# A change to a kernel

A Trainium2 kernel in raw Bass. Each change is traced through the code before it is run; then its result is given, and at the end why.

## The inputs

From the reference program:

~~~python
kernel_name = 'mk_dlrm_tower_d1_rec_r8_3c10ce'
~~~

The reference program's inputs, by name, type and shape:

~~~text
dense_ctx: float32 [2048, 16]
ids: int32 [2048, 39]
tbl_0: float32 [1000, 64]
tbl_1: float32 [12500, 64]
tbl_2: float32 [125000, 64]
tbl_3: float32 [12500, 64]
tbl_4: float32 [1000, 64]
tbl_5: float32 [1250, 64]
tbl_6: float32 [1250, 64]
tbl_7: float32 [125000, 64]
tbl_8: float32 [1250, 64]
tbl_9: float32 [12500, 64]
tbl_10: float32 [125000, 64]
tbl_11: float32 [1000, 64]
tbl_12: float32 [12500, 64]
tbl_13: float32 [12500, 64]
tbl_14: float32 [12500, 64]
tbl_15: float32 [1000, 64]
tbl_16: float32 [1250, 64]
tbl_17: float32 [1000, 64]
tbl_18: float32 [1000, 64]
tbl_19: float32 [12500, 64]
tbl_20: float32 [1000, 64]
tbl_21: float32 [1000, 64]
tbl_22: float32 [12500, 64]
tbl_23: float32 [1000, 64]
tbl_24: float32 [1000, 64]
tbl_25: float32 [1250, 64]
tbl_26: float32 [1000, 64]
tbl_27: float32 [1250, 64]
tbl_28: float32 [1000, 64]
tbl_29: float32 [1250, 64]
tbl_30: float32 [1000, 64]
tbl_31: float32 [1000, 64]
tbl_32: float32 [1000, 64]
tbl_33: float32 [1000, 64]
tbl_34: float32 [1250, 64]
tbl_35: float32 [1000, 64]
tbl_36: float32 [1000, 64]
tbl_37: float32 [1000, 64]
tbl_38: float32 [1000, 64]
W_top1: float32 [757, 512]
b_top1: float32 [512]
W_top2: float32 [512, 256]
b_top2: float32 [256]
W_top3: float32 [256, 1]
~~~

## The kernel

This version passes the check below. Lines that stand in the diff are not repeated here, as marked.

~~~python
import concourse.bass as bass
from concourse import mybir
from contextlib import ExitStack
VOCABS = [1000, 12500, 125000, 12500, 1000, 1250, 1250, 125000, 1250, 12500, 125000, 1000, 12500,
          12500, 12500, 1000, 1250, 1000, 1000, 12500, 1000, 1000, 12500, 1000, 1000, 1250, 1000,
          1250, 1000, 1250, 1000, 1000, 1000, 1000, 1250, 1000, 1000, 1000, 1000]
BATCH = 2048
DIM = 64
P = 128
NF = len(VOCABS)
NPAIR = NF * (NF - 1) // 2
NDENSE = 16
H1, H2 = 512, 256
R = 32
KINDS = [dict(vocab=1000, q=32, fpg=4), dict(vocab=1250, q=40, fpg=3)]
A_FIELDS = [f for f, v in enumerate(VOCABS) if v == 1000]
B_FIELDS = [f for f, v in enumerate(VOCABS) if v == 1250]
SMALL = A_FIELDS + B_FIELDS
NS = len(SMALL)
GROUPS = []
for fields, kind in ((A_FIELDS, KINDS[0]), (B_FIELDS, KINDS[1])):
    for first in range(0, len(fields), kind["fpg"]):
        n = min(kind["fpg"], len(fields) - first)
        GROUPS.append((kind["q"], n, len(fields) * 0 + first + (0 if kind is KINDS[0] else len(A_FIELDS)),
                       n * kind["q"]))
NG = len(GROUPS)
NGA = sum(g[0] == 32 for g in GROUPS)
MEDIUM = [f for f, v in enumerate(VOCABS) if v == 12500]
MR, MQ = 100, 125
DENSE_MEDIUM = MEDIUM[:1]
GATHERED = MEDIUM[1:] + [f for f, v in enumerate(VOCABS) if v == 125000]
NGAT = len(GATHERED)
ORDER = SMALL + DENSE_MEDIUM + GATHERED
NL = NS + 1
POS = {f: i for i, f in enumerate(ORDER)}
TILES = BATCH // P
# ... lines 37 to 48 stand in the diff
          c_field, c_part, c_pow2, c_onehot, c_select, c_ident, y_out):
    fp32, bf16, fp16, i32 = mybir.dt.float32, mybir.dt.bfloat16, mybir.dt.float16, mybir.dt.int32
    u32 = mybir.dt.uint32
    ALU = mybir.AluOpType
    ACT = mybir.ActivationFunctionType
    AX = mybir.AxisListType
    ctx = ExitStack()
    with ctx:
        def sb(name, shape, dt):
            return ctx.enter_context(nc.sbuf_tensor(name, shape, dt))
        def sem(name):
            return ctx.enter_context(nc.semaphore(name))
        ids_s = sb("ids_s", [P, TILES, NF], i32)
        ids_f = sb("ids_f", [NL, BATCH], i32)
# ... lines 63 to 69 stand in the diff
        mrows = sb("mrows", [MQ, MR * DIM], fp32)
        sums = sb("sums", [P, NG * R + MR], fp32)
# ... lines 72 to 87 stand in the diff
        s_parts = sb("s_parts", [SK, CHUNK], bf16)
        rowv = sb("rowv", [P, 2, CHUNK], fp32)
        z = sb("z", [P, KC - 1, CHUNK], fp32)
        zlast = sb("zlast", [LAST_K, BATCH], fp32)
        w1_s = sb("w1_s", [P, KC, H1], fp32)
        w2_s = sb("w2_s", [P, H1 // P, H2], fp32)
        w3_s = sb("w3_s", [P, H2 // P], fp32)
        b1_s = sb("b1_s", [P, H1 // P], fp32)
        b2_s = sb("b2_s", [P, H2 // P], fp32)
        h1_s = sb("h1_s", [P, H1 // P, CHUNK], fp32)
# ... lines 98 to 105 stand in the diff
        ld_part = sem("ld_part")
        ld_pow2 = sem("ld_pow2")
        ld_onehot = sem("ld_onehot")
        ld_select = sem("ld_select")
        ld_ident = sem("ld_ident")
        ld_rows = [sem(f"ld_rows{g}") for g in range(NG)]
        ld_mrows = [sem(f"ld_mrows{i}") for i in range(2)]
        ld_w = sem("ld_w")
        ld_dense = sem("ld_dense")
        quot_clear = sem("quot_clear")
        sums_clear = sem("sums_clear")
        prep = sem("prep")
        quot_ready = sem("quot_ready")
        bcast_ready = sem("bcast_ready")
        hot_ready = sem("hot_ready")
        mhot_ready = sem("mhot_ready")
        blocks_ready = sem("blocks_ready")
        looked_mm = sem("looked_mm")
# ... lines 124 to 135 stand in the diff
        cut_b_ready = sem("cut_b_ready")
        parts_ready = sem("parts_ready")
        select_ready = sem("select_ready")
        rowv_ready = sem("rowv_ready")
        z_ready = sem("z_ready")
        h1_ready = sem("h1_ready")
        h1_relu = sem("h1_relu")
        h2_ready = sem("h2_ready")
        h2_relu = sem("h2_relu")
        y_ready = sem("y_ready")
        y_copied = sem("y_copied")
# ... lines 147 to 153 stand in the diff
        def _(sp):
            nc.sync.sem_inc(y_stored, 16)
            sp.dma_start(ids_f[:, :], ids_field).then_inc(ld_ids, 16)
# ... lines 157 to 172 stand in the diff
        def _(pool):
            pool.wait_ge(ld_ids_s, 16)
            with nc.gpsimd.Fori(0, CHUNKS // SLOTS) as it:
                for s in range(SLOTS):
                    pool.wait_ge(grows_used[s], it + 1)
                    nc.gpsimd.tensor_copy(
                        index[:, s, :, :], ids_s[:, bass.ds(it * (SLOTS * TPC) + s * TPC, TPC), NL:NF]
                    ).then_inc(index_ready, 1)
                    pool.wait_ge(index_ready, s + 1)
                    for t in range(TPC):
                        for j in range(NGAT):
                            nc.gpsimd.indirect_dma_start(
                                out=grows[:, s, t, j, :], out_offset=None, in_=gathered[j],
                                in_offset=bass.IndirectOffsetOnAxis(ap=index[:, s, t, j:j + 1].bitcast(u32), axis=0),
                            ).then_inc(gathered_in[s], 16)
                nc.gpsimd.sem_clear(index_ready)
# ... lines 189 to 240 stand in the diff
            def link(ins):
                chain[0] += 1
                ins.then_inc(prep, 1)
                dve.wait_ge(prep, chain[0])
# ... lines 245 to 376 stand in the diff
                        pe.wait_ge(hot_ready, b * NG + 1)
                    elif g >= 7:
                        pe.wait_ge(hot_ready, b * NG + g - 5)
                    nc.tensor.matmul(ps[0:used, g % 7, :], onehot_w[:, g, 0:used], quot[:, bass.ds(b * 512, 512)],
                                     start=True, stop=True).then_inc(bcast_ready, 1)
                pe.wait_ge(mhot_ready, b + 1)
                nc.tensor.matmul(ps[0:MQ, 7, :], onehot_w[:, NG, 0:MQ], quot[:, bass.ds(b * 512, 512)],
                                 start=True, stop=True).then_inc(bcast_ready, 1)
# ... lines 385 to 457 stand in the diff
    import concourse.bacc as bacc
    from concourse.bass_utils import run_bass_kernel_spmd
    f32 = np.float32
    arrays = {}
    ids = np.ascontiguousarray(inputs["ids"])[:, ORDER]
    arrays["ids_sample"] = np.ascontiguousarray(ids.reshape(TILES, P, NF).transpose(1, 0, 2))
    arrays["ids_field"] = np.ascontiguousarray(ids[:, :NL].T)
    def filled(f, rows):
        table = np.asarray(inputs[f"tbl_{f}"])
        return np.concatenate([table, table[:rows - table.shape[0]]]).reshape(-1, R * DIM)
    arrays["rows_a"] = np.concatenate([filled(f, 32 * R) for f in A_FIELDS]).reshape(NGA, P, R * DIM)
    arrays["rows_b"] = np.concatenate([filled(f, 40 * R) for f in B_FIELDS])
    arrays["medium"] = np.asarray(inputs[f"tbl_{DENSE_MEDIUM[0]}"]).reshape(MQ, MR * DIM)
    for j, f in enumerate(GATHERED):
        arrays[f"gathered_{j}"] = np.asarray(inputs[f"tbl_{f}"])
    arrays["dense_t"] = np.ascontiguousarray(np.asarray(inputs["dense_ctx"]).T)
    arrays["w1"] = np.asarray(inputs["W_top1"])
    arrays["b1"] = np.ascontiguousarray(np.asarray(inputs["b_top1"]).reshape(H1 // P, P).T)
    arrays["w2"] = np.asarray(inputs["W_top2"])
    arrays["b2"] = np.ascontiguousarray(np.asarray(inputs["b_top2"]).reshape(H2 // P, P).T)
    arrays["w3"] = np.ascontiguousarray(np.asarray(inputs["W_top3"]).reshape(H2 // P, P).T)
    c_field = np.zeros((NL, 2), f32)
    c_field[:, 0], c_field[:, 1] = (R - 1) / 2, 1 / R
    c_field[NS:, 0], c_field[NS:, 1] = (MR - 1) / 2, 1 / MR
    part = np.arange(P)
    c_part = np.zeros((P, 12), f32)
    c_part[:, 0] = part
    for k in range(4):
        c_part[:, 1 + k] = part // 32 == k
    for k in range(3):
# ... lines 488 to 501 stand in the diff
    for n, (i, j) in enumerate(zip(rows, cols)):
        c_select[:, POS[i], 0, n] = 1
        c_select[:, POS[j], 1, n] = 1
    arrays["c_field"], arrays["c_part"], arrays["c_pow2"], arrays["c_onehot"] = c_field, c_part, c_pow2, c_onehot
    arrays["c_select"] = c_select.reshape(SK, 2, KC * P).astype(ml_dtypes.bfloat16)
    arrays["c_ident"] = np.eye(P, dtype=f32)
    nc = bacc.Bacc("TRN2", target_bir_lowering=False, num_devices=1)
    ap = {n: nc.dram_tensor(n, a.shape, mybir.dt.from_np(a.dtype), kind="ExternalInput").ap() for n, a in arrays.items()}
    y = nc.dram_tensor("y_out", (1, BATCH), mybir.dt.float32, kind="ExternalOutput").ap()
    tower(nc, ap["ids_sample"], ap["ids_field"], ap["rows_a"], ap["rows_b"], ap["medium"],
          [ap[f"gathered_{j}"] for j in range(NGAT)], ap["dense_t"], ap["w1"], ap["b1"], ap["w2"], ap["b2"],
          ap["w3"], ap["c_field"], ap["c_part"], ap["c_pow2"], ap["c_onehot"], ap["c_select"], ap["c_ident"], y)
    r = run_bass_kernel_spmd(nc, [arrays], core_ids=[0])
    return r.results[0]["y_out"].reshape(BATCH, 1)
~~~

## The check

Each version is built for the chip and then run in the instruction-level simulator with its race detector on. The run must end, and the outputs must be finite and agree with the reference within bounds. A version can fail by a data race, a semaphore race, a deadlock, NaN or inf, wrong values, a read of memory that it has not written, or a refusal by the build. The simulator fills memory that was never written with NaN and refuses most reads of bytes that still belong to an earlier tile.

## Change 1, to the kernel above

~~~diff
--- before.py
+++ after.py
@@ -37,12 +37,13 @@
 CHUNK = 256
 TPC = CHUNK // P
 CHUNKS = BATCH // CHUNK
-SLOTS = 4
+SLOTS = 2
 RING = 4
 KC = (NPAIR + NDENSE + P - 1) // P
 LAST_PAIRS = NPAIR - (KC - 1) * P
 LAST_K = LAST_PAIRS + NDENSE
 PARTS = 3
+QK = 64 + NS
 SK = PARTS * NF
 ROUND = 12582912.0
 def tower(nc, ids_sample, ids_field, rows_a, rows_b, medium, gathered, dense_t, w1, b1, w2, b2, w3,
@@ -63,7 +64,7 @@
         field_c = sb("field_c", [NL, 2], fp32)
         part_c = sb("part_c", [P, 12], fp32)
         pow2 = sb("pow2", [P, 7], i32)
-        onehot_w = sb("onehot_w", [65, NG + 1, P], fp16)
+        onehot_w = sb("onehot_w", [QK, NG + 1, P], fp16)
         select_w = sb("select_w", [SK, 2, KC * P], bf16)
         ident = sb("ident", [P, P], fp32)
         rows = sb("rows", [P, RING, R * DIM], fp32)
@@ -72,16 +73,16 @@
         rest = sb("rest", [P, NG * R + MR], fp32)
         sum_parts = sb("sum_parts", [P, PARTS, NG * R + MR], bf16)
         blocks = sb("blocks", [P, PARTS, NG, P], bf16)
-        quot = sb("quot", [65, BATCH], fp16)
+        quot = sb("quot", [QK, BATCH], fp16)
         hot = sb("hot", [P, NG + 1, BATCH], bf16)
         mquot = sb("mquot", [P, 2, TILES], fp32)
         mlow = sb("mlow", [P, TILES], i32)
-        bits = sb("bits", [P, 2, 2, NS, 5], i32)
-        mbits = sb("mbits", [P, 2, 2, 7], i32)
-        looked = sb("looked", [P, TILES, NL], fp32)
+        bits = sb("bits", [P, NS, 5], i32)
+        mbits = sb("mbits", [P, 7], i32)
         index = sb("index", [P, SLOTS, TPC, NGAT], i32)
         grows = sb("grows", [P, SLOTS, TPC, NGAT, DIM], fp32)
         s_all = sb("s_all", [P, TPC, PARTS, NF], fp32)
+        gsums = sb("gsums", [P, TPC, NGAT], fp32)
         cut_a = sb("cut_a", [SK, CHUNK], bf16)
         rest_a = sb("rest_a", [SK, CHUNK], fp32)
         cut_b = sb("cut_b", [SK, CHUNK], bf16)
@@ -98,8 +99,10 @@
         h2_s = sb("h2_s", [P, H2 // P, CHUNK], fp32)
         y_s = sb("y_s", [1, CHUNK], fp32)
         ps = ctx.enter_context(nc.psum_tensor("ps", [P, 8, 512], fp32))
-        X = [ps[:, 4 * s:4 * s + 4, :].rearrange("p (t b) n -> p t (b n)", t=2) for s in range(2)]
-        B_ROW, B_COL, B_SUM, B_H2 = 4, 5, 6, 7
+        X = ps[:, 0:2, :].rearrange("p b n -> p (b n)")
+        B_H1, B_ROW, B_COL, B_SUM, B_H2 = 2, 4, 5, 6, 7
+        def h1_ps(m):
+            return ps[:, B_H1 + m // 2, m % 2 * CHUNK:(m % 2 + 1) * CHUNK]
         ld_ids = sem("ld_ids")
         ld_ids_s = sem("ld_ids_s")
         ld_field = sem("ld_field")
@@ -124,12 +127,12 @@
         bits_ready = sem("bits_ready")
         small_step = sem("small_step")
         medium_step = sem("medium_step")
-        looked_ready = [sem(f"looked_ready{u}") for u in range(2)]
+        picked = sem("picked")
         index_ready = sem("index_ready")
         gathered_in = [sem(f"gathered_in{s}") for s in range(SLOTS)]
         grows_used = [sem(f"grows_used{s}") for s in range(SLOTS)]
         rows_used = sem("rows_used")
-        s_ready = sem("s_ready")
+        sums_in = sem("sums_in")
         st_ready = sem("st_ready")
         cut_a_ready = sem("cut_a_ready")
         rest_a_ready = sem("rest_a_ready")
@@ -147,7 +150,7 @@
         y_stored = sem("y_stored")
         NW = 7
         QB = BATCH // 512
-        PAIRS = TILES // 2
+        M1, M2 = H1 // P, H2 // P
         NZ = (KC + 1) // 2
         block = ctx.enter_context(nc.Block())
         @block.sync
@@ -157,16 +160,33 @@
             sp.dma_start(field_c[:, :], c_field).then_inc(ld_field, 16)
             sp.dma_start(onehot_w[:, :, :], c_onehot).then_inc(ld_onehot, 16)
             sp.dma_start(part_c[:, :], c_part).then_inc(ld_part, 16)
-            for g, (q, n, first, used) in enumerate(GROUPS):
-                src = rows_a[g, :, :] if q == 32 else rows_b[(first - len(A_FIELDS)) * q:(first - len(A_FIELDS) + n) * q, :]
+            def load_group(g):
+                q, n, first, used = GROUPS[g]
+                at = (first - len(A_FIELDS)) * q
+                src = rows_a[g, :, :] if g < NGA else rows_b[at:at + used, :]
                 if g >= RING:
                     sp.wait_ge(rows_used, g - RING + 1)
                 sp.dma_start(rows[0:used, g % RING, :], src).then_inc(ld_rows[g], 16)
+            for g in range(RING):
+                load_group(g)
             half = MR // 2 * DIM
             for i in range(2):
-                sp.dma_start(mrows[:, i * half:(i + 1) * half], medium[:, i * half:(i + 1) * half]).then_inc(ld_mrows[i], 16)
+                sp.dma_start(mrows[:, i * half:(i + 1) * half],
+                             medium[:, i * half:(i + 1) * half]).then_inc(ld_mrows[i], 16)
+            for g in range(RING, NG):
+                load_group(g)
+            sp.dma_start(ident[:, :], c_ident).then_inc(ld_ident, 16)
+            sp.dma_start(select_w[:, :, :], c_select).then_inc(ld_select, 16)
+            sp.dma_start(zlast[LAST_PAIRS:LAST_K, :], dense_t).then_inc(ld_w, 16)
+            sp.dma_start(b1_s[:, :], b1).then_inc(ld_w, 16)
+            sp.dma_start(b2_s[:, :], b2).then_inc(ld_w, 16)
+            sp.dma_start(w3_s[:, :], w3).then_inc(ld_w, 16)
+            sp.dma_start(w1_s[:, 0:KC - 1, :],
+                         w1[0:(KC - 1) * P, :].rearrange("(c p) n -> p c n", p=P)).then_inc(ld_w, 16)
+            sp.dma_start(w1_s[0:LAST_K, KC - 1, :], w1[(KC - 1) * P:NPAIR + NDENSE, :]).then_inc(ld_w, 16)
+            sp.dma_start(w2_s[:, :, :], w2.rearrange("(c p) n -> p c n", p=P)).then_inc(ld_w, 16)
             with nc.sync.Fori(0, CHUNKS) as c:
-                sp.wait_ge(y_copied, c + 2)
+                sp.wait_ge(y_copied, c + 1)
                 sp.dma_start(y_out[:, bass.ds(c * CHUNK, CHUNK)], y_s[:, :]).then_inc(y_stored, 16)
             sp.wait_ge(y_stored, 16 * CHUNKS + 16)
         @block.gpsimd
@@ -189,52 +209,52 @@
         @block.scalar
         def _(act):
             nc.scalar.sem_inc(hot_ready, 1)
-            nc.scalar.sem_inc(y_copied, 1)
             act.dma_start(ids_s[:, :, :], ids_sample).then_inc(ld_ids_s, 16)
             act.dma_start(pow2[:, :], c_pow2).then_inc(ld_pow2, 16)
-            act.dma_start(ident[:, :], c_ident).then_inc(ld_ident, 16)
-            act.dma_start(select_w[:, :, :], c_select).then_inc(ld_select, 16)
-            act.dma_start(w1_s[:, 0:KC - 1, :], w1[0:(KC - 1) * P, :].rearrange("(c p) n -> p c n", p=P)).then_inc(ld_w, 16)
-            act.dma_start(w1_s[0:LAST_K, KC - 1, :], w1[(KC - 1) * P:NPAIR + NDENSE, :]).then_inc(ld_w, 16)
-            act.dma_start(w2_s[:, :, :], w2.rearrange("(c p) n -> p c n", p=P)).then_inc(ld_w, 16)
-            act.dma_start(w3_s[:, :], w3).then_inc(ld_w, 16)
-            act.dma_start(b1_s[:, :], b1).then_inc(ld_w, 16)
-            act.dma_start(b2_s[:, :], b2).then_inc(ld_w, 16)
-            act.dma_start(zlast[LAST_PAIRS:LAST_K, :], dense_t).then_inc(ld_w, 16)
+            act.wait_ge(ld_part, 16)
             with nc.scalar.Fori(0, QB) as b:
                 for g, (q, n, first, used) in enumerate(GROUPS):
                     act.wait_ge(bcast_ready, b * (NG + 1) + g + 1)
-                    nc.scalar.activation(hot[0:used, g, bass.ds(b * 512, 512)], ps[0:used, g % 7, :],
-                                         ACT.Relu).then_inc(hot_ready, 1)
+                    nc.scalar.activation(hot[0:used, g, bass.ds(b * 512, 512)], ps[0:used, g % 7, :], ACT.Relu,
+                                         bias=part_c[0:used, 10:11] if g < NGA else part_c[0:used, 11:12]
+                                         ).then_inc(hot_ready, 1)
             act.wait_ge(ld_w, 16 * NW)
-            with nc.scalar.Fori(0, CHUNKS) as c:
-                act.wait_ge(st_ready, c + 2)
+            def cut(c):
+                act.wait_ge(st_ready, c + 1)
                 nc.scalar.activation(cut_a[:, :], ps[0:SK, B_SUM, 0:CHUNK], ACT.Copy).then_inc(cut_a_ready, 1)
                 act.wait_ge(rest_a_ready, c + 1)
                 nc.scalar.activation(cut_b[:, :], rest_a[:, :], ACT.Copy).then_inc(cut_b_ready, 1)
-                for k in range(NZ):
-                    act.wait_ge(select_ready, c * NZ + k + 1)
-                    if k > 0:
-                        act.wait_ge(z_ready, c * NZ + k)
-                    if k < NZ - 1:
-                        nc.scalar.activation(rowv[:, :, :], ps[:, B_ROW, :].rearrange("p (a n) -> p a n", a=2),
-                                             ACT.Copy).then_inc(rowv_ready, 2)
-                    else:
-                        nc.scalar.activation(rowv[:, 0, :], ps[:, B_ROW, 0:CHUNK], ACT.Copy).then_inc(rowv_ready, 1)
-                        nc.scalar.activation(rowv[0:LAST_PAIRS, 1, :], ps[0:LAST_PAIRS, B_ROW, CHUNK:],
-                                             ACT.Copy).then_inc(rowv_ready, 1)
-                for m in range(H1 // P):
-                    act.wait_ge(h1_ready, c * (H1 // P) + m + 1)
-                    nc.scalar.activation(h1_s[:, m, :], ps[:, m, 0:CHUNK], ACT.Relu,
-                                         bias=b1_s[:, m:m + 1]).then_inc(h1_relu, 1)
-                for m in range(H2 // P):
-                    act.wait_ge(h2_ready, c * (H2 // P) + m + 1)
-                    nc.scalar.activation(h2_s[:, m, :], ps[:, B_H2 if m == 0 else B_COL, 0:CHUNK], ACT.Relu,
+            def row_factor(c, k):
+                act.wait_ge(select_ready, c * NZ + k + 1)
+                if k < NZ - 1:
+                    nc.scalar.activation(rowv[:, :, :], ps[:, B_ROW, :].rearrange("p (a n) -> p a n", a=2),
+                                         ACT.Copy).then_inc(rowv_ready, 1)
+                else:
+                    nc.scalar.activation(rowv[:, 0, :], ps[:, B_ROW, 0:CHUNK], ACT.Copy)
+                    nc.scalar.activation(rowv[0:LAST_PAIRS, 1, :], ps[0:LAST_PAIRS, B_ROW, CHUNK:],
+                                         ACT.Copy).then_inc(rowv_ready, 1)
+            def layers(c, last):
+                row_factor(c, 1)
+                row_factor(c, 2)
+                for m in range(M1):
+                    act.wait_ge(h1_ready, c * M1 + m + 1)
+                    nc.scalar.activation(h1_s[:, m, :], h1_ps(m), ACT.Relu, bias=b1_s[:, m:m + 1]).then_inc(h1_relu, 1)
+                if not last:
+                    cut(c + 1)
+                for m in range(M2):
+                    act.wait_ge(h2_ready, c * M2 + m + 1)
+                    nc.scalar.activation(h2_s[:, m, :], ps[:, B_H2, m * CHUNK:(m + 1) * CHUNK], ACT.Relu,
                                          bias=b2_s[:, m:m + 1]).then_inc(h2_relu, 1)
+                if not last:
+                    row_factor(c + 1, 0)
                 act.wait_ge(y_ready, c + 1)
                 act.wait_ge(y_stored, (c + 1) * 16)
-                nc.scalar.activation(y_s[:, :], ps[0:1, B_ROW, 0:CHUNK],
-                                     ACT.Copy).then_inc(y_copied, 1)
+                nc.scalar.activation(y_s[:, :], ps[0:1, B_SUM, CHUNK:2 * CHUNK], ACT.Copy).then_inc(y_copied, 1)
+            cut(0)
+            row_factor(0, 0)
+            with nc.scalar.Fori(0, CHUNKS - 1) as c:
+                layers(c, False)
+            layers(CHUNKS - 1, True)
         @block.vector
         def _(dve):
             chain = [0]
@@ -245,132 +265,144 @@
             nc.vector.sem_inc(mhot_ready, 1)
             for s in range(SLOTS):
                 nc.vector.sem_inc(grows_used[s], 1)
-            for u in range(2):
-                nc.vector.sem_inc(looked_ready[u], 1)
             nc.vector.memset(quot[:, :].bitcast(fp32), 0.0).then_inc(quot_clear, 1)
             nc.vector.memset(sums[:, :], 0.0).then_inc(sums_clear, 1)
             dve.wait_ge(quot_clear, 1)
-            nc.vector.memset(quot[64:65, :], 1.0).then_inc(quot_ready, 1)
             dve.wait_ge(ld_ids, 16)
             dve.wait_ge(ld_field, 16)
             link(nc.vector.tensor_scalar(ids_f[:, :].bitcast(fp32), ids_f[:, :], field_c[:, 0:1], field_c[:, 1:2],
                                          ALU.subtract, ALU.mult))
             link(nc.vector.tensor_scalar(quot[0:NL, :], ids_f[:, :].bitcast(fp32), ROUND, ROUND, ALU.add, ALU.subtract))
-            nc.vector.tensor_tensor(quot[32:32 + NS, :], quot[0:NS, :], quot[0:NS, :], ALU.mult).then_inc(quot_ready, 1)
+            nc.vector.tensor_tensor(quot[64:QK, :], quot[0:NS, :], quot[0:NS, :], ALU.mult).then_inc(quot_ready, 1)
+            dve.wait_ge(ld_part, 16)
+            def one_hot_medium(b):
+                dve.wait_ge(bcast_ready, (b + 1) * (NG + 1))
+                nc.vector.tensor_scalar(hot[0:MQ, NG, b * 512:(b + 1) * 512], ps[0:MQ, 7, :], part_c[0:MQ, 0:1],
+                                        None, ALU.is_equal).then_inc(mhot_ready, 1)
+            def sum_group(g):
+                used = GROUPS[g][3]
+                dve.wait_ge(ld_rows[g], 16)
+                nc.vector.tensor_reduce(sums[0:used, g * R:(g + 1) * R],
+                                        rows[0:used, g % RING, :].rearrange("p (r d) -> p r d", d=DIM), AX.X,
+                                        ALU.add).then_inc(rows_used, 1)
+            dve.wait_ge(sums_clear, 1)
+            for g in range(RING):
+                sum_group(g)
+                if g:
+                    one_hot_medium(g - 1)
             dve.wait_ge(ld_ids_s, 16)
             mid = ids_s[:, :, NS]
             link(nc.vector.tensor_scalar(mquot[:, 0, :], mid, (MR - 1) / 2, 1.0 / MR, ALU.subtract, ALU.mult))
             link(nc.vector.tensor_scalar(mquot[:, 1, :], mquot[:, 0, :], ROUND, ROUND, ALU.add, ALU.subtract))
             link(nc.vector.scalar_tensor_tensor(out=mlow[:, :], in0=mquot[:, 1, :], scalar=-float(MR), in1=mid,
                                                 op0=ALU.mult, op1=ALU.add))
-            dve.wait_ge(ld_part, 16)
-            def one_hot_medium(b):
-                dve.wait_ge(bcast_ready, (b + 1) * (NG + 1))
-                nc.vector.tensor_scalar(hot[0:MQ, NG, b * 512:(b + 1) * 512], ps[0:MQ, 7, :], part_c[0:MQ, 0:1],
-                                        None, ALU.is_equal).then_inc(mhot_ready, 1)
-            dve.wait_ge(sums_clear, 1)
-            for g, (q, n, first, used) in enumerate(GROUPS):
-                dve.wait_ge(ld_rows[g], 16)
-                ins = nc.vector.tensor_reduce(sums[0:used, g * R:(g + 1) * R],
-                                              rows[0:used, g % RING, :].rearrange("p (r d) -> p r d", d=DIM), AX.X, ALU.add).then_inc(rows_used, 1)
-                if g % 2:
-                    one_hot_medium(g // 2)
             for i in range(2):
                 dve.wait_ge(ld_mrows[i], 16)
                 h = MR // 2
-                ins = nc.vector.tensor_reduce(
+                nc.vector.tensor_reduce(
                     sums[0:MQ, NG * R + i * h:NG * R + (i + 1) * h],
-                    mrows[:, i * h * DIM:(i + 1) * h * DIM].rearrange("p (r d) -> p r d", d=DIM), AX.X, ALU.add)
-            link(ins)
+                    mrows[:, i * h * DIM:(i + 1) * h * DIM].rearrange("p (r d) -> p r d", d=DIM), AX.X,
+                    ALU.add)
+            for g in range(RING, NG):
+                sum_group(g)
+                if g == RING:
+                    one_hot_medium(3)
+            dve.wait_ge(rows_used, NG)
             link(nc.vector.tensor_copy(sum_parts[:, 0, :], sums[:, :]))
             link(nc.vector.tensor_tensor(rest[:, :], sums[:, :], sum_parts[:, 0, :], ALU.subtract))
             link(nc.vector.tensor_copy(sum_parts[:, 1, :], rest[:, :]))
             link(nc.vector.tensor_tensor(sum_parts[:, 2, :], rest[:, :], sum_parts[:, 1, :], ALU.subtract))
             small = sum_parts[:, :, 0:NG * R].rearrange("p a (g r) -> p a g r", r=R)
             for f in range(4):
-                ins = nc.vector.tensor_scalar(blocks[:, :, 0:NGA, f * R:(f + 1) * R], small[:, :, 0:NGA, :],
-                                              part_c[:, 1 + f:2 + f], None, ALU.mult)
+                nc.vector.tensor_scalar(blocks[:, :, 0:NGA, f * R:(f + 1) * R], small[:, :, 0:NGA, :],
+                                        part_c[:, 1 + f:2 + f], None, ALU.mult)
             for f in range(3):
                 ins = nc.vector.tensor_scalar(blocks[:, :, NGA:NG, f * R:(f + 1) * R], small[:, :, NGA:NG, :],
                                               part_c[:, 5 + f:6 + f], None, ALU.mult)
             ins.then_inc(blocks_ready, 1)
             dve.wait_ge(ld_pow2, 16)
-            with nc.vector.Fori(0, PAIRS // 2) as i:
-                for u in range(2):
-                    nc.vector.tensor_tensor(
-                        bits[:, u, :, :, :],
-                        ids_s[:, bass.ds(i * 4 + 2 * u, 2), 0:NS].unsqueeze(3).broadcast_to([P, 2, NS, 5]),
-                        pow2[:, 0:5].unsqueeze(1).unsqueeze(1).broadcast_to([P, 2, NS, 5]),
-                        ALU.bitwise_and).then_inc(bits_ready, 1)
-                    dve.wait_ge(looked_mm, i * 2 + u + 1)
-                    nc.vector.tensor_tensor(
-                        mbits[:, u, :, :],
-                        mlow[:, bass.ds(i * 4 + 2 * u, 2)].unsqueeze(2).broadcast_to([P, 2, 7]),
-                        pow2[:, :].unsqueeze(1).broadcast_to([P, 2, 7]),
-                        ALU.bitwise_and).then_inc(bits_ready, 1)
-                    dve.wait_ge(bits_ready, 2 * u + 2)
-                    x = X[u][:, :, 0:NS * R].rearrange("p t (f r) -> p t f r", r=R)
-                    xm = X[u][:, :, NS * R:NS * R + MR]
-                    for step in range(7):
-                        k = 64 >> step
-                        n = min(k, MR - k)
+            x_small = X[:, 0:NS * R].rearrange("p (f r) -> p f r", r=R)
+            x_mid = X[:, NS * R:NS * R + MR]
+            def pick(c, t):
+                tile = c * TPC + t
+                nc.vector.tensor_tensor(
+                    bits[:, :, :], ids_s[:, bass.ds(tile, 1), 0:NS].rearrange("p t f -> p (t f)").unsqueeze(2).broadcast_to([P, NS, 5]),
+                    pow2[:, 0:5].unsqueeze(1).broadcast_to([P, NS, 5]), ALU.bitwise_and).then_inc(bits_ready, 1)
+                dve.wait_ge(looked_mm, tile + 1)
+                nc.vector.tensor_tensor(mbits[:, :], mlow[:, bass.ds(tile, 1)].broadcast_to([P, 7]), pow2[:, :],
+                                        ALU.bitwise_and).then_inc(bits_ready, 1)
+                dve.wait_ge(bits_ready, 2)
+                for step in range(7):
+                    k = 64 >> step
+                    n = min(k, MR - k)
+                    if step > 0:
+                        dve.wait_ge(medium_step, step)
+                    nc.vector.copy_predicated(x_mid[:, 0:n], mbits[:, 6 - step:7 - step].broadcast_to([P, n]),
+                                              x_mid[:, k:k + n]).then_inc(medium_step, 1)
+                    if step < 5:
+                        k = 16 >> step
                         if step > 0:
-                            dve.wait_ge(medium_step, u * 7 + step)
+                            dve.wait_ge(small_step, step)
                         nc.vector.copy_predicated(
-                            xm[:, :, 0:n], mbits[:, u, :, 6 - step:7 - step].broadcast_to([P, 2, n]),
-                            xm[:, :, k:k + n]).then_inc(medium_step, 1)
-                        if step < 5:
-                            k = 16 >> step
-                            if step > 0:
-                                dve.wait_ge(small_step, u * 5 + step)
-                            nc.vector.copy_predicated(
-                                x[:, :, :, 0:k], bits[:, u, :, :, 4 - step:5 - step].broadcast_to([P, 2, NS, k]),
-                                x[:, :, :, k:2 * k]).then_inc(small_step, 1)
-                    dve.wait_ge(small_step, u * 5 + 5)
-                    nc.vector.tensor_copy(looked[:, bass.ds(i * 4 + 2 * u, 2), 0:NS],
-                                          x[:, :, :, 0]).then_inc(looked_ready[u], 1)
-                    dve.wait_ge(medium_step, u * 7 + 7)
-                    nc.vector.tensor_copy(looked[:, bass.ds(i * 4 + 2 * u, 2), NS:NL],
-                                          xm[:, :, 0:1]).then_inc(looked_ready[u], 1)
+                            x_small[:, :, 0:k], bits[:, :, 4 - step:5 - step].broadcast_to([P, NS, k]),
+                            x_small[:, :, k:2 * k]).then_inc(small_step, 1)
+                dve.wait_ge(small_step, 5)
+                nc.vector.tensor_copy(s_all[:, t, :, 0:NS], x_small[:, :, 0].unsqueeze(1).broadcast_to([P, PARTS, NS]))
+                dve.wait_ge(medium_step, 7)
+                nc.vector.tensor_copy(s_all[:, t, :, NS:NL], x_mid[:, 0:1].unsqueeze(1).broadcast_to([P, PARTS, 1])).then_inc(picked, 1)
                 for step_sem in (bits_ready, small_step, medium_step):
                     nc.vector.sem_clear(step_sem)
-            for u in range(2):
-                dve.wait_ge(looked_ready[u], PAIRS + 1)
-            with nc.vector.Fori(0, CHUNKS // SLOTS) as it:
+            def sum_gathered(s, it):
+                dve.wait_ge(gathered_in[s], (it + 1) * (16 * TPC * NGAT))
+                nc.vector.tensor_reduce(gsums[:, :, :], grows[:, s, :, :, :], AX.X,
+                                        ALU.add).then_inc(grows_used[s], 1)
+                dve.wait_ge(grows_used[s], it + 2)
+                nc.vector.tensor_copy(s_all[:, :, :, NL:NF],
+                                      gsums[:, :, :].unsqueeze(2).broadcast_to([P, TPC, PARTS, NGAT])
+                                      ).then_inc(sums_in, 1)
+            def cut(c):
+                dve.wait_ge(cut_a_ready, c + 1)
+                nc.vector.scalar_tensor_tensor(out=rest_a[:, :], in0=cut_a[:, :], scalar=part_c[0:SK, 8:9],
+                                               in1=ps[0:SK, B_SUM, 0:CHUNK], op0=ALU.mult,
+                                               op1=ALU.add).then_inc(rest_a_ready, 1)
+                dve.wait_ge(cut_b_ready, c + 1)
+                nc.vector.scalar_tensor_tensor(out=s_parts[:, :], in0=cut_b[:, :], scalar=part_c[0:SK, 9:10],
+                                               in1=rest_a[:, :], op0=ALU.mult, op1=ALU.add).then_inc(parts_ready, 1)
+            def products(c, k):
+                dve.wait_ge(rowv_ready, c * NZ + k + 1)
+                if k < NZ - 1:
+                    nc.vector.tensor_tensor(z[:, 2 * k:2 * k + 2, :], rowv[:, :, :],
+                                            ps[:, B_COL, :].rearrange("p (a n) -> p a n", a=2),
+                                            ALU.mult).then_inc(z_ready, 1)
+                else:
+                    nc.vector.tensor_tensor(z[:, 2 * k, :], rowv[:, 0, :], ps[:, B_COL, 0:CHUNK], ALU.mult)
+                    nc.vector.tensor_tensor(zlast[0:LAST_PAIRS, bass.ds(c * CHUNK, CHUNK)], rowv[0:LAST_PAIRS, 1, :],
+                                            ps[0:LAST_PAIRS, B_COL, CHUNK:], ALU.mult).then_inc(z_ready, 1)
+            def step(c, s_next, it_next):
+                products(c, 1)
+                if s_next is not None:
+                    pick(c + 1, 0)
+                products(c, 2)
+                if s_next is not None:
+                    pick(c + 1, 1)
+                    sum_gathered(s_next, it_next)
+                    cut(c + 1)
+                    products(c + 1, 0)
+            pick(0, 0)
+            pick(0, 1)
+            sum_gathered(0, 0)
+            cut(0)
+            dve.wait_ge(ld_w, 16 * NW)
+            products(0, 0)
+            with nc.vector.Fori(0, CHUNKS // SLOTS - 1) as it:
                 for s in range(SLOTS):
-                    c = it * SLOTS + s
-                    dve.wait_ge(gathered_in[s], (it + 1) * (16 * TPC * NGAT))
-                    dve.wait_ge(st_ready, c + 1)
-                    nc.vector.tensor_reduce(s_all[:, :, 0, NL:NF], grows[:, s, :, :, :], AX.X, ALU.add).then_inc(grows_used[s], 1)
-                    ins = nc.vector.tensor_copy(s_all[:, :, 0, 0:NL], looked[:, bass.ds(it * (SLOTS * TPC) + s * TPC, TPC), :])
-                    ins.then_inc(s_ready, 1)
-                    dve.wait_ge(s_ready, c * 3 + 1)
-                    dve.wait_ge(grows_used[s], it + 2)
-                    for a in (1, 2):
-                        nc.vector.tensor_copy(s_all[:, :, a, :], s_all[:, :, 0, :]).then_inc(s_ready, 1)
-                    dve.wait_ge(cut_a_ready, c + 1)
-                    nc.vector.scalar_tensor_tensor(out=rest_a[:, :], in0=cut_a[:, :], scalar=part_c[0:SK, 8:9],
-                                                   in1=ps[0:SK, B_SUM, 0:CHUNK], op0=ALU.mult,
-                                                   op1=ALU.add).then_inc(rest_a_ready, 1)
-                    dve.wait_ge(cut_b_ready, c + 1)
-                    nc.vector.scalar_tensor_tensor(out=s_parts[:, :], in0=cut_b[:, :], scalar=part_c[0:SK, 9:10],
-                                                   in1=rest_a[:, :], op0=ALU.mult, op1=ALU.add).then_inc(parts_ready, 1)
-                    for k in range(NZ):
-                        dve.wait_ge(rowv_ready, (c * NZ + k + 1) * 2)
-                        if k < NZ - 1:
-                            nc.vector.tensor_tensor(z[:, 2 * k:2 * k + 2, :], rowv[:, :, :],
-                                                    ps[:, B_COL, :].rearrange("p (a n) -> p a n", a=2),
-                                                    ALU.mult).then_inc(z_ready, 1)
-                        else:
-                            nc.vector.tensor_tensor(z[:, 2 * k, :], rowv[:, 0, :], ps[:, B_COL, 0:CHUNK], ALU.mult)
-                            nc.vector.tensor_tensor(zlast[0:LAST_PAIRS, bass.ds(c * CHUNK, CHUNK)],
-                                                    rowv[0:LAST_PAIRS, 1, :], ps[0:LAST_PAIRS, B_COL, CHUNK:],
-                                                    ALU.mult).then_inc(z_ready, 1)
+                    step(it * SLOTS + s, (s + 1) % SLOTS, it + (s + 1) // SLOTS)
+            step(CHUNKS - 2, SLOTS - 1, CHUNKS // SLOTS - 1)
+            step(CHUNKS - 1, None, None)
         @block.tensor
         def _(pe):
-            nc.tensor.sem_inc(st_ready, 1)
             pe.wait_ge(ld_onehot, 16)
-            pe.wait_ge(quot_ready, 2)
+            pe.wait_ge(quot_ready, 1)
             with nc.tensor.Fori(0, QB) as b:
                 for g, (q, n, first, used) in enumerate(GROUPS):
                     if g == 0:
@@ -385,73 +417,91 @@
             pe.wait_ge(blocks_ready, 1)
             pe.wait_ge(hot_ready, QB * NG + 1)
             pe.wait_ge(mhot_ready, QB + 1)
-            with nc.tensor.Fori(0, PAIRS // 2) as i:
-                for u in range(2):
-                    pe.wait_ge(looked_ready[u], i * 2 + 1)
-                    for t in range(2):
-                        at = i * (4 * P) + (2 * u + t) * P
-                        for g, (q, n, first, used) in enumerate(GROUPS):
-                            for a in range(PARTS):
-                                nc.tensor.matmul(X[u][:, t, first * R:(first + n) * R],
-                                                 hot[0:used, g, bass.ds(at, P)], blocks[0:used, a, g, 0:n * R],
-                                                 start=a == 0, stop=a == PARTS - 1)
-                        for a in range(PARTS):
-                            ins = nc.tensor.matmul(X[u][:, t, NS * R:NS * R + MR], hot[0:MQ, NG, bass.ds(at, P)],
-                                                   sum_parts[0:MQ, a, NG * R:], start=a == 0, stop=a == PARTS - 1)
-                    ins.then_inc(looked_mm, 1)
-            for u in range(2):
-                pe.wait_ge(looked_ready[u], PAIRS + 1)
-            pe.wait_ge(ld_ident, 16)
-            pe.wait_ge(ld_select, 16)
-            pe.wait_ge(ld_w, 16 * NW)
-            with nc.tensor.Fori(0, CHUNKS) as c:
-                pe.wait_ge(s_ready, (c + 1) * 3)
+            def look_up(c, t):
+                tile = c * TPC + t
+                at = tile * P
+                for g, (q, n, first, used) in enumerate(GROUPS):
+                    for a in range(PARTS):
+                        nc.tensor.matmul(X[:, first * R:(first + n) * R], hot[0:used, g, bass.ds(at, P)],
+                                         blocks[0:used, a, g, 0:n * R], start=a == 0, stop=a == PARTS - 1)
+                for a in range(PARTS):
+                    ins = nc.tensor.matmul(X[:, NS * R:NS * R + MR], hot[0:MQ, NG, bass.ds(at, P)],
+                                           sum_parts[0:MQ, a, NG * R:], start=a == 0, stop=a == PARTS - 1)
+                ins.then_inc(looked_mm, 1)
+            def transpose_sums(c):
+                pe.wait_ge(picked, (c + 1) * TPC)
+                pe.wait_ge(sums_in, c + 1)
                 for t in range(TPC):
                     ins = nc.tensor.matmul(ps[0:SK, B_SUM, t * P:(t + 1) * P],
                                            s_all[:, t, :, :].rearrange("p a f -> p (a f)"), ident[:, :],
                                            start=True, stop=True)
                 ins.then_inc(st_ready, 1)
-                pe.wait_ge(parts_ready, c + 1)
-                def select(k):
-                    if k == 0:
-                        pe.wait_ge(y_copied, c + 1)
-                    else:
-                        pe.wait_ge(z_ready, c * NZ + k)
-                    for side, bank in ((0, B_ROW), (1, B_COL)):
-                        for a in range(2):
-                            kc = 2 * k + a
-                            m = P if kc < KC - 1 else LAST_PAIRS
-                            ins = nc.tensor.matmul(ps[0:m, bank, a * CHUNK:(a + 1) * CHUNK],
-                                                   select_w[:, side, kc * P:kc * P + m], s_parts[:, :],
-                                                   start=True, stop=True)
-                    ins.then_inc(select_ready, 1)
-                select(0)
-                for k in range(NZ):
-                    if k + 1 < NZ:
-                        select(k + 1)
-                    pe.wait_ge(z_ready, c * NZ + k + 1)
+            def select(c, k):
+                if k == 0:
+                    pe.wait_ge(parts_ready, c + 1)
+                else:
+                    pe.wait_ge(z_ready, c * NZ + k)
+                for side, bank in ((0, B_ROW), (1, B_COL)):
                     for a in range(2):
                         kc = 2 * k + a
-                        for m in range(H1 // P):
-                            if kc < KC - 1:
-                                ins = nc.tensor.matmul(ps[:, m, 0:CHUNK], w1_s[:, kc, m * P:(m + 1) * P], z[:, kc, :],
-                                                       start=kc == 0, stop=False)
-                            else:
-                                nc.tensor.matmul(ps[:, m, 0:CHUNK], w1_s[0:LAST_K, kc, m * P:(m + 1) * P],
-                                                 zlast[:, bass.ds(c * CHUNK, CHUNK)],
-                                                 start=False, stop=True).then_inc(h1_ready, 1)
-                for m in range(H2 // P):
-                    for k in range(H1 // P):
+                        m = P if kc < KC - 1 else LAST_PAIRS
+                        ins = nc.tensor.matmul(ps[0:m, bank, a * CHUNK:(a + 1) * CHUNK],
+                                               select_w[:, side, kc * P:kc * P + m], s_parts[:, :],
+                                               start=True, stop=True)
+                ins.then_inc(select_ready, 1)
+            def layer1(c, k):
+                pe.wait_ge(z_ready, c * NZ + k + 1)
+                for kc in (2 * k, 2 * k + 1):
+                    for m in range(M1):
+                        if kc < KC - 1:
+                            nc.tensor.matmul(h1_ps(m), w1_s[:, kc, m * P:(m + 1) * P], z[:, kc, :],
+                                             start=kc == 0 and m % 2 == 0, stop=False, skip_group_check=True)
+                        else:
+                            nc.tensor.matmul(h1_ps(m), w1_s[0:LAST_K, kc, m * P:(m + 1) * P],
+                                             zlast[:, bass.ds(c * CHUNK, CHUNK)], start=False, stop=True,
+                                             skip_group_check=True).then_inc(h1_ready, 1)
+            def layer2(c):
+                for m in range(M2):
+                    for k in range(M1):
                         if m == 0:
-                            pe.wait_ge(h1_relu, c * (H1 // P) + k + 1)
-                        ins = nc.tensor.matmul(ps[:, B_H2 if m == 0 else B_COL, 0:CHUNK], w2_s[:, k, m * P:(m + 1) * P],
-                                               h1_s[:, k, :], start=k == 0, stop=k == H1 // P - 1)
+                            pe.wait_ge(h1_relu, c * M1 + k + 1)
+                        ins = nc.tensor.matmul(ps[:, B_H2, m * CHUNK:(m + 1) * CHUNK], w2_s[:, k, m * P:(m + 1) * P],
+                                               h1_s[:, k, :], start=k == 0, stop=k == M1 - 1)
                     ins.then_inc(h2_ready, 1)
-                for k in range(H2 // P):
-                    pe.wait_ge(h2_relu, c * (H2 // P) + k + 1)
-                    ins = nc.tensor.matmul(ps[0:1, B_ROW, 0:CHUNK], w3_s[:, k:k + 1], h2_s[:, k, :],
-                                           start=k == 0, stop=k == H2 // P - 1)
+            def layer3(c):
+                for k in range(M2):
+                    pe.wait_ge(h2_relu, c * M2 + k + 1)
+                    ins = nc.tensor.matmul(ps[0:1, B_SUM, CHUNK:2 * CHUNK], w3_s[:, k:k + 1], h2_s[:, k, :],
+                                           start=k == 0, stop=k == M2 - 1)
                 ins.then_inc(y_ready, 1)
+            def step(c, last):
+                select(c, 1)
+                layer1(c, 0)
+                if not last:
+                    look_up(c + 1, 0)
+                select(c, 2)
+                layer1(c, 1)
+                if not last:
+                    pe.wait_ge(picked, (c + 1) * TPC + 1)
+                    look_up(c + 1, 1)
+                layer1(c, 2)
+                if not last:
+                    transpose_sums(c + 1)
+                layer2(c)
+                if not last:
+                    select(c + 1, 0)
+                layer3(c)
+            look_up(0, 0)
+            pe.wait_ge(picked, 1)
+            look_up(0, 1)
+            pe.wait_ge(ld_ident, 16)
+            transpose_sums(0)
+            pe.wait_ge(ld_select, 16)
+            select(0, 0)
+            pe.wait_ge(ld_w, 16 * NW)
+            with nc.tensor.Fori(0, CHUNKS - 1) as c:
+                step(c, False)
+            step(CHUNKS - 1, True)
 def kernel(**inputs):
     import numpy as np
     import ml_dtypes
@@ -488,14 +538,15 @@
         c_part[:, 5 + k] = part // 40 == k
     c_part[:, 8] = -1.0 * (part >= NF)
     c_part[:, 9] = -1.0 * (part >= 2 * NF)
+    c_part[:, 10] = 1 - (part % 32) ** 2
+    c_part[:, 11] = 1 - (part % 40) ** 2
     c_pow2 = np.tile(2 ** np.arange(7, dtype=np.int32), (P, 1)).astype(np.int32)
-    c_onehot = np.zeros((65, NG + 1, P), np.float16)
+    c_onehot = np.zeros((QK, NG + 1, P), np.float16)
     for g, (q, n, first, used) in enumerate(GROUPS):
         for p in range(used):
             h = p % q
             c_onehot[first + p // q, g, p] = 2 * h
-            c_onehot[32 + first + p // q, g, p] = -1
-            c_onehot[64, g, p] = 1 - h * h
+            c_onehot[64 + first + p // q, g, p] = -1
     c_onehot[NS, NG, :] = 1
     c_select = np.zeros((PARTS, NF, 2, KC * P), f32)
     rows, cols = np.triu_indices(NF, k=1)
~~~

### Trace

1. Hunks in order.
 - Constants: `SLOTS` 4→2, and `QK = 64 + NS`.
 - Buffers: `onehot_w` and `quot` get QK rows; `bits` and `mbits` shrink; `looked` goes; `gsums` is new.
 - PSUM: `X` becomes banks 0-1, `h1_ps(m)` banks 2-3 with two halves each, and y moves to `B_SUM`.
 - Semaphores: `picked` and `sums_in` replace `looked_ready` and `s_ready`.
 - Sync takes the weight loads. ACT gets a bias in the one-hot and a software pipeline.
 - DVE gets `pick`, `sum_gathered`, `cut`, `products`. PE gets `look_up`, `transpose_sums`, `select`, `layer1`-`layer3`.
 - Host: `c_part` columns 10 and 11, and moved `c_onehot` rows.

2. Sizes. There are 20 fields of 1000, 8 of 1250, 8 of 12500 and 3 of 125000. So NS=28, NL=29, NG=8, NGA=5, NGAT=10, NPAIR=741, KC=6, LAST_PAIRS=101, LAST_K=117, SK=117, NZ=3, QK=92. SBUF use mostly falls, so no sum is needed.

3. One-hot. Is every row of `quot` written? The memset covers all 92, rows 0:29 follow, then `quot[64:QK, :]` gets 28 squares. Row 28 (medium) is not squared. The result is 2hq - q² plus bias 1 - h², which is 1-(q-h)². Squares reach at most 39²=1521, exact in fp16. ACT runs `act.wait_ge(ld_part, 16)` before using the bias. `quot_ready` now has one increment and PE waits for 1.

4. Sums. `link(ins)` is gone; does anything cover the `mrows` reductions, which have no increment? Groups 4..7 are reduced after them on the same engine, and `dve.wait_ge(rows_used, NG)` waits for the eighth. The Trainium skill's PSUM page calls the VectorE queue strict FIFO, so the last reduction completes after the `mrows` ones. On sync, group 4 waits for `rows_used` 1, and DVE reduces groups 0..3 without needing later loads. `one_hot_medium(0..2)` needs the broadcast stage, which needs `onehot_w`, `quot`, ACT and the earlier `mhot_ready` increments of DVE. No cycle appears.

5. Loads. `ld_w` has seven DMAs on sync, matching NW=7, and is only waited for at 112. ACT, DVE and PE each wait before first use.

6. Gather. The pool runs 4 trips of 2 slots, 20 DMAs each. `gathered_in[s]` reaches (it+1)·320. Chunk c+1 uses slot (c+1)%2: at s=0 slot 1 with `it`, at s=1 slot 0 with `it + 1`, and `step(6, 1, 3)` serves chunk 7. `grows_used` starts at 1 and rises per reduction, so the waits it+1 and it+2 agree. `gsums` is rewritten only after `cut`, which depends on `st_ready`, which follows `sums_in`.

7. Lookup. Do matmuls stay in one bank? Group 3 ends at column 512, group 4 starts there, group 7 ends at 896, and the medium occupies 896-996. Each three-part group closes before the next start. PE waits for `picked` (c+1)·2 in `transpose_sums(c)` before `look_up(c+1, 0)`, and for the odd count before `look_up(c+1, 1)`. DVE waits for `looked_mm` tile+1. Banks 0-1 are therefore never shared in time.

8. `pick`. `bits_ready` reaches 2, `medium_step` 7 and `small_step` 5; each is fully waited for before `sem_clear`, so no increment is outstanding. `s_all` is overwritten only after `cut(c)`, which follows the transposes. The rearrange `"p t f -> p (t f)"` merges a size-1 dimension; whether the builder takes it is not shown.

9. Deadlock. In step c, PE does select 1, layer1 0, look_up, select 2, layer1 1, look_up, layer1 2, transposes, layer2, select(c+1,0), layer3. DVE does products 1, pick, products 2, pick, sums, cut, products(c+1,0). ACT does row factors 1 and 2, four h1 relus, cut, two h2 relus, row factor 0, y. At c=0, select 1 needs `z_ready` 1 from the prologue; transposes need `picked` 4 and `sums_in` 2, which DVE reaches without layer2; layer2 needs the relus that ACT issues before its cut. Every wait is met. At c=7 the next-chunk parts drop out on all three engines together.

10. Reuse. `rowv` is rewritten after `select_ready`, whose select waited for the earlier product; for k=0 through `parts_ready`, behind products 2 in DVE order. `z` and `s_parts` follow likewise. `y_s`: `y_stored` is 16 at the start, ACT needs 16(c+1), and sync now waits for `y_copied` c+1, which agrees with the removed initial increment.

11. `B_SUM` is shared by transposes and y. Layer3(c) comes after `select(c + 1, 0)`, which waited for `parts_ready`, so both reads of the transposed half are over. The y copy precedes row factor (c+1,1) on ACT, hence `z_ready` 3(c+1)+2, hence the next transposes. That is ordered.

12. h1 accumulation. `start=kc == 0 and m % 2 == 0`: m=0 clears the bits of bank 2, then m=1 without start overwrites; m=2 and m=3 act the same in bank 3. The values come out right.

13. h1 reading. On kc=5 each matmul carries `.then_inc(h1_ready, 1)`. At c=0, m=0 raises it to 1, and ACT's `act.wait_ge(h1_ready, c * M1 + m + 1)` passes, so it reads bank 2 columns 0:256. PE meanwhile issues m=1 into bank 2 columns 256:512, all 128 partitions, with no wait between. Is there any order? None: ACT needs only 1, and PE waits for nothing from ACT before `layer2`. The PSUM page says a TensorE write and a ScalarE read of one bank and quadrant collide even at disjoint columns. The earlier code put each m in its own bank. The same happens with m=2 and 3 in bank 3.

14. h2. `ps[:, B_H2, m * CHUNK:(m + 1) * CHUNK]` puts both halves in bank 7. The m=0 increment releases ACT while PE runs four more matmuls for m=1 in that bank. The removed line used `B_H2 if m == 0 else B_COL`, two banks. This is a longer overlap of the same kind.

15. Weighing. Values, counts, slots and wait chains hold, so wrong values, deadlock and unwritten reads look unlikely. The unordered same-bank accesses of steps 13 and 14 are met on every schedule in chunk 0, h1 first. The bytes are disjoint, so the fault depends on the race detector judging by bank, and a pass stays possible. The forecast is a PSUM bank conflict.

Verdict before the run: it fails with a data race (chance of passing: 42 in 100).

### Result

The version failed with a data race.

~~~text
PsumBankConflict: PSUM bank conflict (core 0): Activation READ(ps) and the earlier PE WRITE(ps) both use PSUM bank 2, partitions 0-31, and nothing orders them: the earlier instruction is PE instruction #180 and engine Activation is only synchronized with PE instructions through #179.
Prior Instruction I-1272 :  PE Matmult out=[dt.float32@ps_set+1280:[[4096, 128], [1, 256]]] in=[dt.float32@zlast_set:R[PE_tmp_1269][[2048, 117], [1, 256]], dt.float32@w1_s_set+2688:[[3072, 117], [1, 128]]] start_tensor_calc=False stop_tensor_calc=True tile_size=(128, 128) tile_position=(0, 0)  update:S[h1_ready]++1
Current Instruction I-378 : ACT Activation wait:S[h1_ready]>=R[Activation_tmp_375] out=[dt.float32@h1_s_set:[[1024, 128], [1, 256]]] in=[dt.float32@ps_set+1024:[[4096, 128], [1, 256]], dt.float32@b1_s_set:[[4, 128], [1, 1]], 1, 0] func=ActivationFunctionType.Relu  update:S[h1_relu]++1
~~~

## Trying a fix

Step 13 found this fault, at `h1_ready`: PE instruction #180 writes bank 2's second half, while Activation is synchronized only through #179, the first half's last matmul. Step 14 names the same slip at `h2_ready`. Each ACT read must await its bank's last increment; PE needs no change.

~~~diff
--- before.py
+++ after.py
@@ -238,10 +238,10 @@
                 row_factor(c, 2)
                 for m in range(M1):
-                    act.wait_ge(h1_ready, c * M1 + m + 1)
+                    act.wait_ge(h1_ready, c * M1 + m // 2 * 2 + 2)
                     nc.scalar.activation(h1_s[:, m, :], h1_ps(m), ACT.Relu, bias=b1_s[:, m:m + 1]).then_inc(h1_relu, 1)
                 if not last:
                     cut(c + 1)
                 for m in range(M2):
-                    act.wait_ge(h2_ready, c * M2 + m + 1)
+                    act.wait_ge(h2_ready, c * M2 + M2)
                     nc.scalar.activation(h2_s[:, m, :], ps[:, B_H2, m * CHUNK:(m + 1) * CHUNK], ACT.Relu,
                                          bias=b2_s[:, m:m + 1]).then_inc(h2_relu, 1)
~~~

ACT reads bank 2 after increment 2 of the chunk, bank 3 after 4 and bank 7 after both of `h2_ready`, so PE's writes there are over. PE waits for no relu within a bank's pair, so no deadlock arises; the next chunk's writes follow `h1_relu` and `h2_relu`. Counts stay. The risk left is a later fault that the early stop hid, such as in the half-bank accumulation or the last chunk; a pass is likely. Chance of passing: 85 in 100.

The patched version passed the check.

The run confirms that the check finds no conflict once ACT waits for both halves; the patched version was not run on a chip. The patch cures the fault: its waits add the order that the bank rule demands. It gives up the overlap of the first half's relu with the second half's matmuls, and keeps the packed banks and the pipeline. No run was made without the `h2_ready` hunk, so that the check would have stopped there too is read from the code and not shown. One sentence of the try is too broad: within bank 7's pair PE does wait, for `h1_relu`. ACT gives those counts before it waits for `h2_ready`, so no deadlock follows.

## Why change 1 failed

The deciding rule is the Trainium skill's PSUM page's: two engines on one bank and quadrant at the same time collide even at disjoint columns. The page's chip measurements include TensorE write against ScalarE read, raising `PSUM_COLLISION` with wrong read data when accesses overlap in time. So a chip would be exposed to harm; this kernel was not run on one.

Before the change, `ps[:, m, 0:CHUNK]` gave each m its own bank, so a signal per m was enough.

The trace in hindsight. The forecast was right. Step 13 decided it: it saw the first increment release ACT into a bank that PE was still writing, and applied the bank rule.

Step 14's second place, in `B_H2`, was not reached by the message. The patched version mends it too, by waiting for `c * M2 + M2`.

Step 8 left the `"p t f -> p (t f)"` merge open, and step 15 whether the detector judges by bank. The result settles both: the program was built and the detector does.

To carry over. When a change packs two matmul outputs that another engine reads into one PSUM bank, check that each read is ordered against every matmul into that bank in the same quadrants, not just against the one whose columns it reads. Either the reader waits for the matmul, as in the patch, or the matmul waits for the read.
